# Clamped 8-bit quantised channel transform followed by covariance attention layer

A Trainium2 kernel in raw Bass, and a series of changes to it. Each change is traced through the code, then its result is given.

The first block applies ReLU to each sample, multiplies it by `u` in split parts, keeps per-channel maxima and minima, and stores `NL` samples in `p0_dram` while `RES` samples stay in `p_res`. The second block streams `p0_dram` back through the four tiles of `pt`; the vector engine quantises these tiles into bytes in `qt`, and those of `p_res` into `q_res`, the scalar engine sums it into `qsum` while copying it in place, and the sync engine stores it to `q_dram`. The weights are rescaled between those rounds. The last block loads `q_dram` into `q8`, converts it to `qr`, and works through chunks of columns for the covariance, the attention and the output. Counting semaphores such as `quantised`, `summed`, `q_stored` and `p_loaded` order the engines and the transfers.

## The inputs

The reference program's inputs, by name, type and shape:

~~~text
x: float32 [32, 256, 56, 56]
L0_conv_u: float32 [256, 256]
L0_conv_clampVal: float32 [256]
L1_conv_w_conv1: float32 [256, 256]
L1_conv_g1: float32 [256]
L1_conv_b1: float32 [256]
L1_conv_w_dr: float32 [128, 256]
L1_conv_b_dr: float32 [128]
L1_conv_g_dr: float32 [128]
L1_conv_be_dr: float32 [128]
L1_conv_g_row: float32 [128]
L1_conv_be_row: float32 [128]
L1_conv_w_row: float32 [128, 4, 128]
L1_conv_b_row: float32 [512]
L1_conv_w_fc: float32 [256, 512]
L1_conv_b_fc: float32 [256]
~~~

## The kernel

This version passes the check below. Parts that the changes do not touch are left out, as marked.

~~~python
from contextlib import ExitStack
import concourse.bass as bass
from concourse import mybir
from concourse.alu_op_type import AluOpType as ALU
ACT = mybir.ActivationFunctionType
F32 = mybir.dt.float32
F32R = mybir.dt.float32r
F16 = mybir.dt.float16
I8 = mybir.dt.int8
AX_X = mybir.AxisListType.X
AX_XY = mybir.AxisListType.XY
P = 128
BANK = 512
BN = 1.0 / (1.0 + 1e-5) ** 0.5
LEVELS = 255.0
HALF = 128.0
TOP = 2.0 ** 15
LIFT = 2.0 ** 14
TINY = 1e-20
def wait_from(eng, semaphore, value):
    if not (isinstance(value, int) and value <= 0):
        eng.wait_ge(semaphore, value)
def layer_kernel(nc, x, u, clamp, w1, g1, b1, wdr, b_dr, g_dr, be_dr, g_row, be_row,
                 w_row, b_row, w_fc, b_fc, out):
    N, C, HH, WW = x.shape
    M = HH * WW
    K = C // P
    J = w_row.shape[1]
    RES = 4
    NL = N - RES
    assert C == 2 * P and wdr.shape[0] == P and NL % 2 == 0 and NL // 2 >= 2 * RES + 3
    x_v = x.rearrange("n (k p) h w -> n p k (h w)", p=P)
    out_v = out.rearrange("n (k p) h w -> n p k (h w)", p=P)
    p0_dram = nc.dram_tensor("p0_scratch", [N, K, P, M], F32, kind="Internal").ap()
    p0_v = p0_dram.rearrange("n k p m -> n p k m")
    q_dram = nc.dram_tensor("q_scratch", [N, P, K, M], I8, kind="Internal").ap()
    with ExitStack() as ctx:
        def sb(name, shape, dt=F32, stack=ctx):
            return stack.enter_context(nc.sbuf_tensor(name, shape, dt))
        def ps(name, shape, stack):
            return stack.enter_context(nc.psum_tensor(name, shape, F32))
        def sem(name):
            return ctx.enter_context(nc.semaphore(name))
        u_sb = sb("u_sb", [P, K, C])
        w1_sb = sb("w1_sb", [P, K, C])
        wdr_sb = sb("wdr_sb", [P, C])
        wrow_sb = sb("wrow_sb", [P, J, P])
        wfc_sb = sb("wfc_sb", [P, K, J * P])
        cv = sb("cv", [P, K])
        ncv = sb("ncv", [P, K])
        g1_sb = sb("g1_sb", [P, K])
# ... lines 52 to 66 left out
        G = BANK // P
# ... lines 68 to 93 left out
        SUBS = 4
        S = M // SUBS
        SC = S // 2
# ... lines 97 to 101 left out
        PER = NL // RES
# ... lines 103 to 110 left out
        with ExitStack() as a:
# ... lines 112 to 122 left out
            def p_psum(k, m):
                return pp[:, k % 2, m, :, 0:SC]
            @block.sync
            def _(sp):
# ... lines 127 to 142 left out
                def load(n, turn, k):
                    sp.wait_ge(split_done, SUBS * (turn - 1) + k + 1)
                    sp.dma_start(xs[:, k], x_v[n, :, :, k * S:(k + 1) * S]).then_inc(x_loaded[k], 16)
                def store(n, k):
                    sp.wait_ge(p_ready, SUBS * n + k + 1)
                    sp.dma_start(p0_v[n, :, :, k * S:(k + 1) * S], po[k]).then_inc(p_stored[k], 16)
                def load_and_store(n_load, n_store, turn, first=False):
                    for k in range(SUBS):
                        load(n_load, turn, k)
                        if k > 0:
                            store(n_store, k - 1)
                        elif not first:
                            store(n_store - 1, SUBS - 1)
                def group(r, more):
                    load_and_store(PER * r + 1, PER * r, (PER + 1) * r + 1, first=True)
                    with sp.Fori(1, PER - 1) as s:
                        load_and_store(PER * r + s + 1, PER * r + s, (PER + 1) * r + s + 1)
                    load_and_store(NL + r, PER * r + PER - 1, (PER + 1) * r + PER)
                    if more:
                        load(PER * r + PER, (PER + 1) * r + PER + 1, 0)
                    store(PER * r + PER - 1, SUBS - 1)
                    if more:
                        for k in range(1, SUBS):
                            load(PER * r + PER, (PER + 1) * r + PER + 1, k)
# ... lines 167 to 170 left out
            def _(act):
                def sample(i):
                    for k in range(SUBS):
                        g = SUBS * i + k
                        act.wait_ge(x_loaded[k], 16 * (i + 1))
                        for m in range(K):
                            last = nc.scalar.activation(xs[:, k, m], xs[:, k, m], ACT.Relu,
                                                        accum_out=xsum[:, m, bass.ds(g, 1)])
                        last.then_inc(relu_done, 1)
                        wait_from(act, mm_done, K * (g - 1))
                        act.wait_ge(relu_done, g + 1)
                        nc.scalar.activation(xh[:, k % 2], xs[:, k], ACT.Copy).then_inc(high_done, 1)
                sample(0)
                with act.Fori(1, N) as i:
                    sample(i)
                for k in range(SUBS):
                    act.wait_ge(p_stored[k], 16 * NL + 16)
                act.wait_ge(params_loaded, 16 * (5 + 4 * K + 5))
                nc.scalar.activation(g1_sb[:], g1_sb[:], ACT.Copy, scale=BN)
                nc.scalar.activation(grow_sb[:], grow_sb[:], ACT.Copy, scale=BN / M)
                nc.scalar.activation(ncv[:], cv[:], ACT.Copy, scale=-1.0)
                for j in range(J):
                    nc.scalar.activation(wfc_t[:, j, 0, :], wrow_sb[:, j, :], ACT.Copy, scale=berow_sb[:, 0:1],
                                         accum_out=rconst[:, j:j + 1])
                nc.scalar.activation(gdr_sb[:], gdr_sb[:], ACT.Copy, scale=BN).then_inc(act_step, 1)
                act.wait_ge(act_step, 1)
                for k in range(K):
# ... lines 198 to 205 left out
            def _(pool):
# ... lines 207 to 211 left out
                def sample(i):
                    for k in range(SUBS):
                        g = SUBS * i + k
                        pool.wait_ge(high_done, g + 1)
                        wait_from(pool, mm_done, K * (g - 1))
                        nc.gpsimd.tensor_tensor(xl[:, k % 2], xs[:, k], xh[:, k % 2].bitcast(F32),
                                                ALU.subtract).then_inc(split_done, 1)
                sample(0)
                with pool.Fori(1, N) as i:
# ... lines 221 to 227 left out
                        def multiply(m, parts, first, final):
                            for n, (lhs, rhs) in enumerate(parts):
                                for c in range(2):
                                    last = nc.tensor.matmul(
                                        pp[:, k % 2, m, c, 0:SC], lhs, rhs[:, c * SC:(c + 1) * SC],
                                        start=first and n == 0, stop=final and n == len(parts) - 1)
                            return last
# ... lines 235 to 247 left out
            def _(dve):
                dve.wait_ge(u_loaded, 16)
                nc.vector.tensor_copy(uh[:], u_sb[:]).then_inc(u_split, 1)
                dve.wait_ge(u_split, 1)
                nc.vector.tensor_tensor(ul[:], u_sb[:], uh[:].bitcast(F32), ALU.subtract).then_inc(u_split, 1)
                def evacuate(g, k, target, last):
                    for m in range(K):
                        dve.wait_ge(mm_done, K * g + m + 1)
                        copy = nc.vector.tensor_scalar(target(m), p_psum(k, m), 0.0, None, ALU.add, ALU.max,
                                                       accum_out=pmax[:, m, bass.ds(g, 1)])
                        if m == K - 1 and last is not None:
                            copy.then_inc(last, 1)
                        nc.vector.tensor_reduce(pmin[:, m, bass.ds(g, 1)], p_psum(k, m), AX_XY,
                                                ALU.min).then_inc(psum_read, 1)
                def stored_sample(n, turn):
                    for k in range(SUBS):
                        dve.wait_ge(p_stored[k], 16 * n + 16)
                        evacuate(SUBS * turn + k, k,
                                 lambda m: po[k][:, m].rearrange("p (c s) -> p c s", c=2), p_ready)
                def resident_sample(r, turn):
                    for k in range(SUBS):
                        evacuate(SUBS * turn + k, k,
                                 lambda m: p_res[:, bass.ds(r, 1), m, k * S:(k + 1) * S].rearrange(
                                     "p o (c s) -> p (o c) s", c=2), None)
                for k in range(SUBS):
                    dve.sem_inc(p_stored[k], 16)
# ... lines 274 to 276 left out
                    resident_sample(r, (PER + 1) * r + PER)
        TILES = 2 * K
        PAIRS = NL // 2
        p_loaded = [sem(f"p_loaded{t}") for t in range(TILES)]
        q_stored = [sem(f"q_stored{s}") for s in range(2)]
        mean_done, shift_done = sem("mean_done"), sem("shift_done")
        res_quantised, res_summed = sem("res_quantised"), sem("res_summed")
        res_stored = [sem(f"res_stored{k}") for k in range(K)]
        quantised, summed = sem("quantised"), sem("summed")
        turned, turned_read = sem("turned"), sem("turned_read")
        scaled_w, scaled_v, abs_done = sem("scaled_w"), sem("scaled_v"), sem("abs_done")
        sums_done, parts_made, weights_done = sem("sums_done"), sem("parts_made"), sem("weights_done")
        rows_made, rows_spread = sem("rows_made"), sem("rows_spread")
        with ExitStack() as b:
            pt = sb("pt", [P, TILES, M], stack=b)
            qt = sb("qt", [P, 2, K, M], I8, stack=b)
            q_res = sb("q_res", [P, K, M], I8, stack=b)
            qa = sb("qa", [P, K], stack=b)
            qb = sb("qb", [P, K], stack=b)
            lo = sb("lo", [P, K], stack=b)
            hi = sb("hi", [P, K], stack=b)
            same = sb("same", [P, K], stack=b)
            ud32, w32, v32 = u_t, w1u_t, wdrg_t
            absw, absv = w1_sb, wdr_sb[:].rearrange("p (k o) -> p k o", k=K)
            absu = u_sb
            diags = wfc_sb[:, 0, 0:3 * P].rearrange("p (n c) -> p n c", n=3)
            row_diags = wfc_sb[:, 1].rearrange("p (n c) -> p n c", n=2 * K)
            scaled_u = u_sb
            shift_ps = ps("shift_ps", [P, BANK], b)
            spread_ps = ps("spread_ps", [P, BANK], b)
            shift, sum_w, plain_bh, sum_v, sum_u = (shift_ps[:, n * K:(n + 1) * K] for n in range(5))
            u_ps = ps("u_ps", [P, K, C], b)
            w1_ps = ps("w1_ps", [P, K, C], b)
            w1u_ps = ps("w1u_ps", [P, K, C], b)
            wdr_ps = ps("wdr_ps", [P, BANK], b)
            wfc_ps = ps("wfc_ps", [P, J, K, P], b)
            rows_ps = u_ps
            block = b.enter_context(nc.Block())
            @block.sync
            def _(sp):
                for k in range(SUBS):
                    sp.wait_ge(p_stored[k], 16 * NL + 16)
                for t in range(TILES):
                    sp.dma_start(pt[:, t], p0_dram[t // K, t % K]).then_inc(p_loaded[t], 16)
                def pair(n, more=True, resident=None):
                    for t in range(TILES):
                        if t % K == K - 1:
                            sp.wait_ge(summed, K * n + t + 1)
                        elif more:
                            sp.wait_ge(quantised, K * n + t + 1)
                        if more:
                            sp.dma_start(pt[:, t], p0_dram[n + 2 + t // K, t % K]).then_inc(p_loaded[t], 16)
                        if t % K == K - 1:
                            sp.dma_start(q_dram[n + t // K], qt[:, t // K]).then_inc(q_stored[t // K], 16)
                            if resident is not None and t == K - 1:
                                i, h = resident
                                sp.dma_start(q_dram[i + NL, :, h], q_res[:, h]).then_inc(res_stored[h], 16)
                pair(0)
                with sp.Fori(0, RES) as i:
                    for h in range(2):
                        pair(4 * i + 2 * h + 2, resident=(i, h))
                with sp.Fori(4 * RES + 2, NL - 2, 2) as n:
                    pair(n)
                pair(NL - 2, more=False)
                for s in range(2):
                    sp.wait_ge(q_stored[s], 16 * PAIRS)
                    sp.wait_ge(res_stored[s], 16 * RES)
            @block.tensor
            def _(pe):
                pe.wait_ge(scaled, 1)
                for k in range(K):
                    for m in range(K):
# ... lines 349 to 374 left out
                for m in range(K):
                    for weights, column, out_sums in ((absw, ones[:, 0:1], sum_w), (w1g_t, None, plain_bh),
                                                      (absu, ones[:, 0:1], sum_u)):
                        for k in range(K):
                            last = nc.tensor.matmul(out_sums[:, m:m + 1], weights[:, k, m * P:(m + 1) * P],
                                                    mn[:, k:k + 1] if column is None else column,
                                                    start=k == 0, stop=k == K - 1)
                last.then_inc(sums_done, 1)
# ... lines 383 to 389 left out
                                            stop=k == K - 1)
                last.then_inc(sums_done, 1)
                pe.wait_ge(parts_made, 1)
                nc.tensor.matmul(spread_ps[:, 0:3 * P], ones[:], diags.rearrange("p n c -> p (n c)"),
                                 start=True, stop=True).then_inc(sums_done, 1)
            @block.scalar
            def _(act):
                act.wait_ge(turned, 1)
                nc.scalar.activation(w1g_t[:], w1_ps[:], ACT.Copy).then_inc(turned_read, 1)
                nc.scalar.activation(u_t[:], u_ps[:], ACT.Copy)
                nc.scalar.activation(wdrg_t[:], wdr_ps[:, 0:K * P].rearrange("p (k o) -> p k o", k=K), ACT.Copy)
                act.wait_ge(turned, 2)
                nc.scalar.activation(wfc_t[:], wfc_ps[:], ACT.Copy)
                def resident_tile(i, h):
                    act.wait_ge(res_quantised, K * i + h + 1)
                    nc.scalar.activation(q_res[:, h], q_res[:, h], ACT.Copy,
                                         accum_out=qsum[:, h, bass.ds(i + NL, 1)]).then_inc(res_summed, 1)
                def two_samples(p):
                    for t in range(TILES):
                        act.wait_ge(quantised, TILES * p + t + 1)
                        nc.scalar.activation(qt[:, t // K, t % K], qt[:, t // K, t % K], ACT.Copy,
                                             accum_out=qsum[:, t % K, bass.ds(2 * p + t // K, 1)]
                                             ).then_inc(summed, 1)
                def round_of_pairs(i):
                    for h in range(2):
                        resident_tile(i, h)
                        two_samples(2 * i + h + 1)
                two_samples(0)
                act.wait_ge(turned, 3)
                nc.scalar.activation(w1u_t[:], w1u_ps[:], ACT.Copy).then_inc(turned_read, 1)
                resident_tile(0, 0)
                two_samples(1)
                act.wait_ge(scaled_w, 1)
                nc.scalar.activation(absu[:], ud32[:], ACT.Abs)
                nc.scalar.activation(absw[:], w32[:], ACT.Abs).then_inc(abs_done, 1)
                resident_tile(0, 1)
# ... lines 426 to 433 left out
            def _(dve):
                steps = [0]
                def settle(ins):
                    steps[0] += 1
                    ins.then_inc(vec_step, 1)
                    dve.wait_ge(vec_step, steps[0])
                dve.wait_ge(relu_done, SUBS * N)
                settle(nc.vector.tensor_reduce(mn[:], xsum[:], AX_X, ALU.add))
                nc.vector.tensor_scalar(mn[:], mn[:], 1.0 / (N * M), None, ALU.mult).then_inc(mean_done, 1)
                nc.vector.tensor_reduce(hi[:], pmax[:], AX_X, ALU.max)
                settle(nc.vector.tensor_reduce(lo[:], pmin[:], AX_X, ALU.min))
                dve.wait_ge(shift_done, 1)
                nc.vector.tensor_tensor(hi[:], hi[:], shift, ALU.subtract)
                settle(nc.vector.tensor_tensor(lo[:], lo[:], shift, ALU.subtract))
                dve.wait_ge(scaled, 1)
                for ext in (hi, lo):
                    settle(nc.vector.tensor_tensor(ext[:], ext[:], ncv[:], ALU.max))
                    settle(nc.vector.tensor_tensor(ext[:], ext[:], cv[:], ALU.min))
                settle(nc.vector.tensor_tensor(hi[:], hi[:], lo[:], ALU.subtract))
                settle(nc.vector.tensor_scalar(same[:], hi[:], 0.0, None, ALU.is_equal))
                nc.vector.tensor_scalar(inv[:], hi[:], 1.0 / LEVELS, None, ALU.mult)
                settle(nc.vector.tensor_tensor(hi[:], hi[:], same[:], ALU.add))
                settle(nc.vector.reciprocal(hi[:], hi[:]))
                nc.vector.tensor_tensor(lo[:], lo[:], shift, ALU.add)
                settle(nc.vector.tensor_scalar(qa[:], hi[:], LEVELS, None, ALU.mult))
                settle(nc.vector.tensor_tensor(qb[:], lo[:], qa[:], ALU.mult))
                settle(nc.vector.tensor_scalar(qb[:], qb[:], -1.0, -HALF, ALU.mult, ALU.add))
                def two_samples(i):
                    for t in range(TILES):
                        dve.wait_ge(p_loaded[t], 16 * (i + 1))
                        if t % K == 0:
                            wait_from(dve, q_stored[t // K], 16 * i)
                        nc.vector.tensor_scalar(qt[:, t // K, t % K], pt[:, t], qa[:, t % K:t % K + 1],
                                                qb[:, t % K:t % K + 1], ALU.mult, ALU.add).then_inc(quantised, 1)
                def resident_tile(i, h):
                    wait_from(dve, res_stored[h], 16 * i)
                    nc.vector.tensor_scalar(q_res[:, h:h + 1], p_res[:, bass.ds(i, 1), h], qa[:, h:h + 1],
                                            qb[:, h:h + 1], ALU.mult, ALU.add).then_inc(res_quantised, 1)
                def round_of_pairs(i):
                    for h in range(2):
                        resident_tile(i, h)
                        two_samples(2 * i + h + 1)
                two_samples(0)
                dve.wait_ge(turned_read, 2)
                for k in range(K):
                    nc.vector.tensor_scalar(ud32[:, k], u_t[:, k], inv[:, k:k + 1], None, ALU.mult)
                    last = nc.vector.tensor_scalar(w32[:, k], w1u_t[:, k], inv[:, k:k + 1], None, ALU.mult)
                last.then_inc(scaled_w, 1)
                resident_tile(0, 0)
                two_samples(1)
                dve.wait_ge(sums_done, 1)
                settle(nc.vector.tensor_tensor(bh, b1_sb[:], plain_bh, ALU.add))
                settle(nc.vector.tensor_scalar(abs_bh, bh, -1.0, None, ALU.mult))
                settle(nc.vector.tensor_tensor(abs_bh, abs_bh, bh, ALU.max))
                settle(nc.vector.scalar_tensor_tensor(out=s_inv[:], in0=sum_w, scalar=LEVELS, in1=abs_bh,
                                                      op0=ALU.mult, op1=ALU.add))
                settle(nc.vector.tensor_scalar(s_inv[:], s_inv[:], TINY, 1.0 / TOP, ALU.max, ALU.mult))
                nc.vector.reciprocal(s_h[:], s_inv[:])
                settle(nc.vector.tensor_scalar(scale_cy[:, :, 0], sum_u, TINY, 1.0 / HALF, ALU.max, ALU.mult))
                settle(nc.vector.reciprocal(s_y[:], scale_cy[:, :, 0]))
                for n, v in enumerate((s_h, s_y)):
                    for m in range(K):
                        last = nc.vector.tensor_scalar(row_diags[:, K * n + m], ident[:], v[:, m:m + 1], None,
                                                       ALU.mult)
                last.then_inc(rows_made, 1)
                for k in range(K):
                    last = nc.vector.tensor_scalar(v32[:, k], wdrg_t[:, k], s_inv[:, k:k + 1], None, ALU.mult)
                last.then_inc(scaled_v, 1)
                settle(nc.vector.tensor_scalar(abs_bd[:, 0:1], bd[:], -1.0, None, ALU.mult))
                nc.vector.tensor_tensor(abs_bd[:, 0:1], abs_bd[:, 0:1], bd[:], ALU.max)
                resident_tile(0, 1)
# ... lines 505 to 511 left out
                settle(nc.vector.tensor_copy(udh[:], scaled_u[:]))
                nc.vector.tensor_tensor(wl[:], w32[:], wh[:], ALU.subtract)
                nc.vector.tensor_tensor(udl[:], scaled_u[:], udh[:], ALU.subtract)
                dve.wait_ge(sums_done, 2)
                settle(nc.vector.scalar_tensor_tensor(out=t_inv[:, 0:1], in0=sum_v[:, 0:1], scalar=TOP,
# ... lines 517 to 520 left out
                for n, v in enumerate((t_d, tb_d, t_inv)):
                    last = nc.vector.tensor_scalar(diags[:, n], ident[:], v[:, 0:1], None, ALU.mult)
                last.then_inc(parts_made, 1)
                nc.vector.tensor_tensor(row_scale[:, 0:1], grow_sb[:], t_inv[:, 0:1], ALU.mult)
# ... lines 525 to 529 left out
                settle(nc.vector.tensor_copy(vh[:], v32[:]))
                nc.vector.tensor_tensor(vl[:], v32[:], vh[:], ALU.subtract)
                for t in range(G):
                    nc.vector.tensor_copy(nb[:, t], spread_ps[:, P:2 * P])
# ... lines 534 to 544 left out
        CH = -(-M // BANK)
# ... lines 546 to 549 left out
        LEAD = 2
        Y_LAG = 4
        assert LEAD + Y_LAG < CH
        q_loaded = [sem(f"q_loaded{a}") for a in range(2)]
        out_stored = [sem(f"out_stored{a}") for a in range(2)]
        mean_q, constant_done, bias_done = sem("mean_q"), sem("constant_done"), sem("bias_done")
        q_converted, z_done, z_read = sem("q_converted"), sem("z_done"), sem("z_read")
        hh_done, h_split, d_done, d_read = sem("hh_done"), sem("h_split"), sem("d_done"), sem("d_read")
        gh_done, g_split, cov_done, cov_read = sem("gh_done"), sem("g_split"), sem("cov_done"), sem("cov_read")
        hl_copied, diag_done, spread_done = sem("hl_copied"), sem("diag_done"), sem("spread_done")
        cov_centred, r_summed, r_done = sem("cov_centred"), sem("r_summed"), sem("r_done")
        weighted_done = sem("weighted_done")
        logits_done, att_done, attb_done = sem("logits_done"), sem("att_done"), sem("attb_done")
        y_done, y_free = sem("y_done"), sem("y_free")
        with ExitStack() as c_:
            def cb(name, shape, dt=F32):
                return sb(name, shape, dt, stack=c_)
            q8 = cb("q8", [P, 2, K, M], I8)
            qr = cb("qr", [P, 2, K, M], F16)
            h32 = cb("h32", [P, 2, K, BANK])
            hh = cb("hh", [P, 2, K, BANK], F16)
            hl = cb("hl", [P, 2, K, BANK], F16)
            g32 = cb("g32", [P, G, P])
            gg = cb("gg", [P, 2, G, 2 * P + 2], F16)
            yo = cb("yo", [P, 2, K, M])
            sb_h = cb("sb_h", [P, K])
            hl_sb = cb("hl_sb", [P, P])
            a_sb = cb("a_sb", [P, P])
            s_sb = cb("s_sb", [P, 1])
            dg = cb("dg", [P, P])
            cov_sb = cb("cov_sb", [P, P])
            prod = cb("prod", [P, J, P])
            r0 = cb("r0", [P, J])
            r = cb("r", [P, J])
            weighted = cb("weighted", [P, K, P])
            att = cb("att", [P, K])
            att_cy = cb("att_cy", [P, K, 2])
            cy = scale_cy[:, :, 1]
            z_ps = ps("z_ps", [P, K, BANK], c_)
# ... lines 589 to 593 left out
            def phases(eng, phase):
                phase(0, 0)
                phase(0, 1)
                with eng.Fori(1, N // 2 - 1) as i:
                    phase(i, 0)
                    phase(i, 1)
                phase(N // 2 - 1, 0)
                phase(N // 2 - 1, 1)
                phase(N // 2, 0)
                phase(N // 2, 1)
            def exists(r2, a, back=0, ahead=0):
                first, final = (r2, r2) if isinstance(r2, int) else (1, N // 2 - 2)
                n = 2 * first + a - back + ahead
                n_last = 2 * final + a - back + ahead
                assert (n >= 0) == (n_last >= 0) and (n < N) == (n_last < N)
                return 0 <= n < N
            def first_chunk(r2, a):
                return 2 * CH * r2 + CH * a
            def has(r2, a, s, lag):
                return exists(r2, a, back=-((s - lag) // CH))
            def columns(c):
                return slice(starts[c], starts[c] + widths[c])
            def output_chunk(r2, a, s):
                return first_chunk(r2, a) - CH + s - Y_LAG, 1 - a if s >= Y_LAG else a, (s - Y_LAG) % CH
            @block.sync
            def _(sp):
                def load(n, r2, a):
                    sp.dma_start(q8[:, a], q_dram[n]).then_inc(q_loaded[a], 16)
                load(0, 0, 0)
                load(1, 0, 1)
                def store(n, a, first, end):
                    part = slice(starts[first], starts[end - 1] + widths[end - 1])
                    sp.wait_ge(y_free, K + K * (CH * n + end))
                    sp.dma_start(out_v[n, :, :, part], yo[:, a, :, part]).then_inc(out_stored[a], 16)
                def phase(r2, a):
                    if exists(r2, a, back=1) and exists(r2, a, ahead=1):
                        sp.wait_ge(q_converted, first_chunk(r2, a))
                        load(2 * r2 + a + 1, r2 + a, 1 - a)
                    if exists(r2, a, back=2) and exists(r2, a, back=1):
                        store(2 * r2 + a - 2, a, 0, CH)
# ... lines 634 to 640 left out
            def _(pe):
                pe.wait_ge(mean_q, 1)
                for m in range(K):
                    for k in range(K):
# ... lines 645 to 654 left out
                def phase(r2, a):
                    for s in range(CH):
                        g = first_chunk(r2, a) + s
                        if exists(r2, a):
                            w = widths[s]
                            pe.wait_ge(q_converted, g + 1)
                            for m in range(K):
                                wait_from(pe, z_read, K * (g - 1) + m + 1)
# ... lines 663 to 722 left out
            def _(act):
# ... lines 724 to 727 left out
                def phase(r2, a):
                    for s in range(CH):
                        g = first_chunk(r2, a) + s
                        if exists(r2, a):
# ... lines 732 to 739 left out
                            nc.scalar.activation(hh[:, par, :, 0:w], h32[:, par, :, 0:w],
                                                 ACT.Copy).then_inc(hh_done, 1)
                        n = 2 * r2 + a
                        if s == Y_LAG and exists(r2, a, back=1):
                            act.wait_ge(logits_done, n)
                            act.wait_ge(y_free, K + K * (first_chunk(r2, a) - CH))
# ... lines 746 to 750 left out
                            for m in range(K):
                                last = nc.scalar.activation(att_cy[:, m], scale_cy[:, m], ACT.Copy,
                                                            scale=att[:, m:m + 1])
                            last.then_inc(attb_done, 1)
                            act.wait_ge(attb_done, n)
                            act.wait_ge(out_stored[1 - a], 16 * (r2 + a))
                        if has(r2, a, s, CH + Y_LAG):
                            o, slot, c = output_chunk(r2, a, s)
                            for m in range(K):
                                act.wait_ge(y_done, K * o + m + 1)
                                nc.scalar.activation(yo[:, slot, m, columns(c)], y_ps[:, m, 0:widths[c]],
                                                     ACT.Identity, scale=att_cy[:, m, 0:1],
                                                     bias=att_cy[:, m, 1:2]).then_inc(y_free, 1)
                phases(act, phase)
            @block.vector
            def _(dve):
                steps = [0]
                def settle(ins):
                    steps[0] += 1
                    ins.then_inc(prepare_step, 1)
                    dve.wait_ge(prepare_step, steps[0])
                dve.wait_ge(summed, TILES * PAIRS)
                dve.wait_ge(res_summed, K * RES)
                def convert(a, c):
                    nc.vector.tensor_copy(qr[:, a, :, columns(c)], q8[:, a, :, columns(c)]).then_inc(q_converted, 1)
                settle(nc.vector.tensor_reduce(mq, qsum[:], AX_X, ALU.add))
                nc.vector.tensor_scalar(mq, mq, 1.0 / (N * M), None, ALU.mult).then_inc(mean_q, 1)
                nc.vector.memset(gg[:], 1.0)
                dve.wait_ge(constant_done, 1)
                nc.vector.tensor_tensor(cy, mn[:], ch_ps[:, 0:K], ALU.subtract).then_inc(constant_done, 1)
                dve.wait_ge(q_loaded[0], 16)
                for c in range(LEAD):
                    convert(0, c)
                dve.wait_ge(constant_done, 3)
                settle(nc.vector.tensor_tensor(bh, b1_sb[:], cov_ps[:, 0:K], ALU.add))
                nc.vector.tensor_tensor(sb_h[:], s_h[:], bh, ALU.mult).then_inc(bias_done, 1)
                def phase(r2, a):
                    n = 2 * r2 + a
                    for s in range(CH):
                        g = first_chunk(r2, a) + s
                        par = (CH * a + s) % 2
                        if s == 1 and exists(r2, a, back=1):
                            dve.wait_ge(cov_done, first_chunk(r2, a))
                            nc.vector.tensor_copy(hl_sb[:], cov_ps[:, P:2 * P]).then_inc(hl_copied, 1)
# ... lines 795 to 797 left out
                            dve.wait_ge(hl_copied, n)
                            nc.vector.tensor_tensor(a_sb[:], cov_ps[:, 0:P], hl_sb[:], ALU.add).then_inc(cov_read, 1)
                        if has(r2, a, s, 1):
                            dw = widths[(s - 1) % CH]
                            dt, dq = -(-dw // P), min(P, dw)
                            dve.wait_ge(d_done, g)
                            nc.vector.scalar_tensor_tensor(out=g32[0:dq, 0:dt], in0=d_ps[0:dq, 1 - par, 0:dt],
                                                           scalar=1.0 / LIFT, in1=nb[0:dq, 0:dt], op0=ALU.mult,
                                                           op1=ALU.max).then_inc(d_read, 1)
                            dve.wait_ge(d_read, g)
                            wait_from(dve, cov_done, g - 2)
                            nc.vector.tensor_copy(gg[0:dq, 1 - par, 0:dt, 0:P], g32[0:dq, 0:dt]).then_inc(gh_done, 1)
                            dve.wait_ge(gh_done, g)
                            nc.vector.tensor_tensor(gg[0:dq, 1 - par, 0:dt, P:2 * P], g32[0:dq, 0:dt],
                                                    gg[0:dq, 1 - par, 0:dt, 0:P], ALU.subtract).then_inc(g_split, 1)
                        if exists(r2, a):
                            w = widths[s]
                            dve.wait_ge(hh_done, g + 1)
                            nc.vector.tensor_tensor(hl[:, par, :, 0:w], h32[:, par, :, 0:w], hh[:, par, :, 0:w],
                                                    ALU.subtract).then_inc(h_split, 1)
                        if s == 2 and exists(r2, a, back=1):
                            dve.wait_ge(spread_done, n)
                            dve.wait_ge(cov_read, n)
                            nc.vector.scalar_tensor_tensor(out=a_sb[:], in0=ch_ps[:, P:2 * P], scalar=s_sb[:, 0:1],
                                                           in1=a_sb[:], op0=ALU.mult,
                                                           op1=ALU.add).then_inc(cov_centred, 1)
                            dve.wait_ge(cov_centred, 2 * n - 1)
                            nc.vector.tensor_tensor(cov_sb[:], ch_ps[:, 0:P], a_sb[:],
                                                    ALU.add).then_inc(cov_centred, 1)
                            dve.wait_ge(cov_centred, 2 * n)
                            for j in range(J):
# ... lines 829 to 832 left out
                            dve.wait_ge(r_summed, n)
                            nc.vector.tensor_tensor(r[:], r0[:], rconst[:], ALU.add).then_inc(r_done, 1)
                        if s == 3 and exists(r2, a, back=1):
                            dve.wait_ge(r_done, n)
# ... lines 837 to 839 left out
                            for j in range(1, J):
                                dve.wait_ge(weighted_done, J * (n - 1) + j)
                                nc.vector.scalar_tensor_tensor(
                                    out=weighted[:], in0=wfc_t[:, j], scalar=r[:, j:j + 1], in1=weighted[:],
                                    op0=ALU.mult, op1=ALU.add).then_inc(weighted_done, 1)
                        if has(r2, a, s, -LEAD):
                            c = (s + LEAD) % CH
# ... lines 847 to 852 left out
_INS = ["x", "L0_conv_u", "L0_conv_clampVal", "L1_conv_w_conv1", "L1_conv_g1", "L1_conv_b1", "L1_conv_w_dr",
        "L1_conv_b_dr", "L1_conv_g_dr", "L1_conv_be_dr", "L1_conv_g_row", "L1_conv_be_row", "L1_conv_w_row",
        "L1_conv_b_row", "L1_conv_w_fc", "L1_conv_b_fc"]
def kernel(**inputs):
# ... lines 857 to 862 left out
    for name in _INS:
        a = _np.ascontiguousarray(inputs[name])
        arrays[f"in_{name}_dram"] = a
        args.append(nc.dram_tensor(f"in_{name}_dram", a.shape, _mybir.dt.from_np(a.dtype), kind="ExternalInput").ap())
    shape = inputs["x"].shape
    args.append(nc.dram_tensor("out_0_dram", shape, _mybir.dt.float32, kind="ExternalOutput").ap())
# ... lines 869 to 872 left out
~~~

## The check

Each version is built for the chip and then run in the instruction-level simulator with its race detector on. The run must end, and the outputs must be finite and agree with the reference within bounds. A version can fail by a data race (a PSUM bank conflict among them), a semaphore race, a deadlock, NaN or inf, wrong values, a read of memory that it has not written, or a refusal by the build. The simulator fills memory that was never written with NaN and refuses most reads of bytes that still belong to an earlier tile.

## Change 1, to the kernel above

This one passes the check and is taken as given; a later change starts from it.

~~~diff
--- before.py
+++ after.py
@@ -6,7 +6,7 @@
 F32 = mybir.dt.float32
 F32R = mybir.dt.float32r
 F16 = mybir.dt.float16
-I8 = mybir.dt.int8
+U8 = mybir.dt.uint8
 AX_X = mybir.AxisListType.X
 AX_XY = mybir.AxisListType.XY
 P = 128
@@ -33,7 +33,7 @@
     out_v = out.rearrange("n (k p) h w -> n p k (h w)", p=P)
     p0_dram = nc.dram_tensor("p0_scratch", [N, K, P, M], F32, kind="Internal").ap()
     p0_v = p0_dram.rearrange("n k p m -> n p k m")
-    q_dram = nc.dram_tensor("q_scratch", [N, P, K, M], I8, kind="Internal").ap()
+    q_dram = nc.dram_tensor("q_scratch", [N, P, K, M], U8, kind="Internal").ap()
     with ExitStack() as ctx:
         def sb(name, shape, dt=F32, stack=ctx):
             return stack.enter_context(nc.sbuf_tensor(name, shape, dt))
@@ -289,10 +289,9 @@
         rows_made, rows_spread = sem("rows_made"), sem("rows_spread")
         with ExitStack() as b:
             pt = sb("pt", [P, TILES, M], stack=b)
-            qt = sb("qt", [P, 2, K, M], I8, stack=b)
-            q_res = sb("q_res", [P, K, M], I8, stack=b)
+            qt = sb("qt", [P, 2, K, M], U8, stack=b)
+            q_res = sb("q_res", [P, K, M], U8, stack=b)
             qa = sb("qa", [P, K], stack=b)
-            qb = sb("qb", [P, K], stack=b)
             lo = sb("lo", [P, K], stack=b)
             hi = sb("hi", [P, K], stack=b)
             same = sb("same", [P, K], stack=b)
@@ -456,19 +455,17 @@
                 settle(nc.vector.reciprocal(hi[:], hi[:]))
                 nc.vector.tensor_tensor(lo[:], lo[:], shift, ALU.add)
                 settle(nc.vector.tensor_scalar(qa[:], hi[:], LEVELS, None, ALU.mult))
-                settle(nc.vector.tensor_tensor(qb[:], lo[:], qa[:], ALU.mult))
-                settle(nc.vector.tensor_scalar(qb[:], qb[:], -1.0, -HALF, ALU.mult, ALU.add))
                 def two_samples(i):
                     for t in range(TILES):
                         dve.wait_ge(p_loaded[t], 16 * (i + 1))
                         if t % K == 0:
                             wait_from(dve, q_stored[t // K], 16 * i)
-                        nc.vector.tensor_scalar(qt[:, t // K, t % K], pt[:, t], qa[:, t % K:t % K + 1],
-                                                qb[:, t % K:t % K + 1], ALU.mult, ALU.add).then_inc(quantised, 1)
+                        nc.vector.tensor_scalar(qt[:, t // K, t % K], pt[:, t], lo[:, t % K:t % K + 1],
+                                                qa[:, t % K:t % K + 1], ALU.subtract, ALU.mult).then_inc(quantised, 1)
                 def resident_tile(i, h):
                     wait_from(dve, res_stored[h], 16 * i)
-                    nc.vector.tensor_scalar(q_res[:, h:h + 1], p_res[:, bass.ds(i, 1), h], qa[:, h:h + 1],
-                                            qb[:, h:h + 1], ALU.mult, ALU.add).then_inc(res_quantised, 1)
+                    nc.vector.tensor_scalar(q_res[:, h:h + 1], p_res[:, bass.ds(i, 1), h], lo[:, h:h + 1],
+                                            qa[:, h:h + 1], ALU.subtract, ALU.mult).then_inc(res_quantised, 1)
                 def round_of_pairs(i):
                     for h in range(2):
                         resident_tile(i, h)
@@ -564,7 +561,7 @@
         with ExitStack() as c_:
             def cb(name, shape, dt=F32):
                 return sb(name, shape, dt, stack=c_)
-            q8 = cb("q8", [P, 2, K, M], I8)
+            q8 = cb("q8", [P, 2, K, M], U8)
             qr = cb("qr", [P, 2, K, M], F16)
             h32 = cb("h32", [P, 2, K, BANK])
             hh = cb("hh", [P, 2, K, BANK], F16)
~~~

## Change 2, to the kernel above

~~~diff
--- before.py
+++ after.py
@@ -291,6 +291,7 @@
             pt = sb("pt", [P, TILES, M], stack=b)
             qt = sb("qt", [P, 2, K, M], I8, stack=b)
             q_res = sb("q_res", [P, K, M], I8, stack=b)
+            unused = sb("unused", [P, M], I8, stack=b)
             qa = sb("qa", [P, K], stack=b)
             qb = sb("qb", [P, K], stack=b)
             lo = sb("lo", [P, K], stack=b)
@@ -320,17 +321,16 @@
                     sp.dma_start(pt[:, t], p0_dram[t // K, t % K]).then_inc(p_loaded[t], 16)
                 def pair(n, more=True, resident=None):
                     for t in range(TILES):
-                        if t % K == K - 1:
-                            sp.wait_ge(summed, K * n + t + 1)
-                        elif more:
+                        if more or t % K == K - 1:
                             sp.wait_ge(quantised, K * n + t + 1)
                         if more:
                             sp.dma_start(pt[:, t], p0_dram[n + 2 + t // K, t % K]).then_inc(p_loaded[t], 16)
+                        if resident is not None and t == 0:
+                            i, h = resident
+                            sp.wait_ge(res_quantised, K * i + h + 1)
+                            sp.dma_start(q_dram[i + NL, :, h], q_res[:, h]).then_inc(res_stored[h], 16)
                         if t % K == K - 1:
                             sp.dma_start(q_dram[n + t // K], qt[:, t // K]).then_inc(q_stored[t // K], 16)
-                            if resident is not None and t == K - 1:
-                                i, h = resident
-                                sp.dma_start(q_dram[i + NL, :, h], q_res[:, h]).then_inc(res_stored[h], 16)
                 pair(0)
                 with sp.Fori(0, RES) as i:
                     for h in range(2):
@@ -402,12 +402,12 @@
                 nc.scalar.activation(wfc_t[:], wfc_ps[:], ACT.Copy)
                 def resident_tile(i, h):
                     act.wait_ge(res_quantised, K * i + h + 1)
-                    nc.scalar.activation(q_res[:, h], q_res[:, h], ACT.Copy,
+                    nc.scalar.activation(unused[:], q_res[:, h], ACT.Copy,
                                          accum_out=qsum[:, h, bass.ds(i + NL, 1)]).then_inc(res_summed, 1)
                 def two_samples(p):
                     for t in range(TILES):
                         act.wait_ge(quantised, TILES * p + t + 1)
-                        nc.scalar.activation(qt[:, t // K, t % K], qt[:, t // K, t % K], ACT.Copy,
+                        nc.scalar.activation(unused[:], qt[:, t // K, t % K], ACT.Copy,
                                              accum_out=qsum[:, t % K, bass.ds(2 * p + t // K, 1)]
                                              ).then_inc(summed, 1)
                 def round_of_pairs(i):
@@ -463,10 +463,12 @@
                         dve.wait_ge(p_loaded[t], 16 * (i + 1))
                         if t % K == 0:
                             wait_from(dve, q_stored[t // K], 16 * i)
+                        wait_from(dve, summed, TILES * (i - 1) + t + 1)
                         nc.vector.tensor_scalar(qt[:, t // K, t % K], pt[:, t], qa[:, t % K:t % K + 1],
                                                 qb[:, t % K:t % K + 1], ALU.mult, ALU.add).then_inc(quantised, 1)
                 def resident_tile(i, h):
                     wait_from(dve, res_stored[h], 16 * i)
+                    wait_from(dve, res_summed, K * (i - 1) + h + 1)
                     nc.vector.tensor_scalar(q_res[:, h:h + 1], p_res[:, bass.ds(i, 1), h], qa[:, h:h + 1],
                                             qb[:, h:h + 1], ALU.mult, ALU.add).then_inc(res_quantised, 1)
                 def round_of_pairs(i):
~~~

The change sends the summing pass's output to a new buffer `unused`, starts the stores of `qt` and `q_res` after quantising, and adds waits on `summed` and `res_summed` before requantising. Two things are to be checked: whether each store's `quantised` or `res_quantised` count covers the bytes it reads, and whether each rewrite of `qt` and `q_res` follows both the store and the sum of the old contents.

`K` is 2 and `TILES` is 4. Round i of the vector engine's `two_samples` raises `quantised` from 4i to 4i + 4, and `pair(n)` serves round n / 2. The `qt` stores wait for K * n + 2 and K * n + 4, which cover both tiles of each slot; `K * i + h + 1` on `res_quantised` covers `q_res[:, h]`.

Before tile t is rewritten in round i, `q_stored` has reached 16 * i and `summed` has reached TILES * (i - 1) + t + 1, the count of the old tile's sum. `res_stored` and `res_summed` do the same for `q_res`. Both places hold.

`unused` is one [P, M] buffer. In the scalar engine's `two_samples(0)`, tile 0 waits for `quantised` 1 and writes all of it; tile 1 waits for `quantised` 2 and writes all of it again. That count is raised without `summed`, since the vector engine's new wait is skipped in round 0. No semaphore orders the two writes, which is a race. A chip would not be harmed: nothing reads `unused`, and the Trainium skill, "TensorE: Matmul & The Clock Gate", calls this queue strict FIFO.

Verdict: it fails with a data race.

Result: the version failed with a data race.

~~~text
RaceCondition: Single-core race (core 0)
WRITE(unused) without proper synchronization with prior op WRITE(unused) which is Activation instruction #405, but this WRITE is only synchronized with Activation instructions through #400.
Prior Instruction I-1533 : ACT Activation wait:S[quantised]>=1 out=[dt.int8@unused_set:[[3136, 128], [1, 3136]], dt.float32@qsum_set:[[64, 128], [1, 1]]] in=[dt.int8@qt_set:[[12544, 128], [1, 3136]], 0, 1, 0] func=ActivationFunctionType.Copy  update:S[summed]++1
Current Instruction I-1535 : ACT Activation wait:S[quantised]>=2 out=[dt.int8@unused_set:[[3136, 128], [1, 3136]], dt.float32@qsum_set+32:[[64, 128], [1, 1]]] in=[dt.int8@qt_set+3136:[[12544, 128], [1, 3136]], 0, 1, 0] func=ActivationFunctionType.Copy  update:S[summed]++1
~~~

## Change 3, on top of change 1

~~~diff
--- before.py
+++ after.py
@@ -14,6 +14,7 @@
 BN = 1.0 / (1.0 + 1e-5) ** 0.5
 LEVELS = 255.0
 HALF = 128.0
+MAGIC = 2.0 ** 23
 TOP = 2.0 ** 15
 LIFT = 2.0 ** 14
 TINY = 1e-20
@@ -769,9 +770,10 @@
                 dve.wait_ge(summed, TILES * PAIRS)
                 dve.wait_ge(res_summed, K * RES)
                 def convert(a, c):
-                    nc.vector.tensor_copy(qr[:, a, :, columns(c)], q8[:, a, :, columns(c)]).then_inc(q_converted, 1)
+                    nc.vector.tensor_scalar(qr[:, a, :, columns(c)], q8[:, a, :, columns(c)], HALF, None,
+                                            ALU.subtract).then_inc(q_converted, 1)
                 settle(nc.vector.tensor_reduce(mq, qsum[:], AX_X, ALU.add))
-                nc.vector.tensor_scalar(mq, mq, 1.0 / (N * M), None, ALU.mult).then_inc(mean_q, 1)
+                nc.vector.tensor_scalar(mq, mq, 1.0 / (N * M), HALF, ALU.mult, ALU.subtract).then_inc(mean_q, 1)
                 nc.vector.memset(gg[:], 1.0)
                 dve.wait_ge(constant_done, 1)
                 nc.vector.tensor_tensor(cy, mn[:], ch_ps[:, 0:K], ALU.subtract).then_inc(constant_done, 1)
~~~

The change subtracts `HALF` from the unsigned bytes in `convert` and from the mean `mq`, and defines a constant `MAGIC`. Two things are to be checked: whether `qr` receives the signed difference exactly when the source `q8` is `U8` and the target `F16`, and whether `mq` is lowered by the same amount, after its scaling, so that the terms built from it match `qr`.

After quantising, `q8` holds whole numbers from 0 to 255. `convert` reads them into the vector engine, whose arithmetic is fp32, subtracts `HALF`, which is 128.0, and writes whole numbers from -128 to 127. `F16` represents every integer of that size exactly, so `qr` receives the signed difference without rounding. Every printed conversion goes through this one function, and it still carries a single `.then_inc(q_converted, 1)`, so the counts that the sync and tensor engines wait for are unchanged.

`mq` is first the settled sum of `qsum`, taken over the unsigned bytes. The next instruction applies its two operations in order: `ALU.mult` by `1.0 / (N * M)`, then `ALU.subtract` of `HALF`. The result is the unsigned mean minus 128, which is the mean of the values in `qr`. It is still one instruction that raises `mean_q`, so `pe.wait_ge(mean_q, 1)` admits only the lowered mean. `qr` and `mq` move by the same 128 and their difference is that of the version it starts from. `MAGIC` is defined and enters no instruction.

Verdict: it passes the check.

Result: the version passed the check.

## Change 4, to the kernel above

~~~diff
--- before.py
+++ after.py
@@ -291,6 +291,7 @@
             pt = sb("pt", [P, TILES, M], stack=b)
             qt = sb("qt", [P, 2, K, M], I8, stack=b)
             q_res = sb("q_res", [P, K, M], I8, stack=b)
+            unused = sb("unused", [P, M], I8, stack=b)
             qa = sb("qa", [P, K], stack=b)
             qb = sb("qb", [P, K], stack=b)
             lo = sb("lo", [P, K], stack=b)
@@ -320,9 +321,7 @@
                     sp.dma_start(pt[:, t], p0_dram[t // K, t % K]).then_inc(p_loaded[t], 16)
                 def pair(n, more=True, resident=None):
                     for t in range(TILES):
-                        if t % K == K - 1:
-                            sp.wait_ge(summed, K * n + t + 1)
-                        elif more:
+                        if more or t % K == K - 1:
                             sp.wait_ge(quantised, K * n + t + 1)
                         if more:
                             sp.dma_start(pt[:, t], p0_dram[n + 2 + t // K, t % K]).then_inc(p_loaded[t], 16)
@@ -407,7 +406,7 @@
                 def two_samples(p):
                     for t in range(TILES):
                         act.wait_ge(quantised, TILES * p + t + 1)
-                        nc.scalar.activation(qt[:, t // K, t % K], qt[:, t // K, t % K], ACT.Copy,
+                        nc.scalar.activation(unused[:], qt[:, t // K, t % K], ACT.Copy,
                                              accum_out=qsum[:, t % K, bass.ds(2 * p + t // K, 1)]
                                              ).then_inc(summed, 1)
                 def round_of_pairs(i):
@@ -463,10 +462,12 @@
                         dve.wait_ge(p_loaded[t], 16 * (i + 1))
                         if t % K == 0:
                             wait_from(dve, q_stored[t // K], 16 * i)
+                        wait_from(dve, summed, TILES * (i - 1) + t + 1)
                         nc.vector.tensor_scalar(qt[:, t // K, t % K], pt[:, t], qa[:, t % K:t % K + 1],
                                                 qb[:, t % K:t % K + 1], ALU.mult, ALU.add).then_inc(quantised, 1)
                 def resident_tile(i, h):
                     wait_from(dve, res_stored[h], 16 * i)
+                    wait_from(dve, res_summed, K * (i - 1) + h + 1)
                     nc.vector.tensor_scalar(q_res[:, h:h + 1], p_res[:, bass.ds(i, 1), h], qa[:, h:h + 1],
                                             qb[:, h:h + 1], ALU.mult, ALU.add).then_inc(res_quantised, 1)
                 def round_of_pairs(i):
~~~

The change sends the pair tiles' summing output to a new buffer `unused`, makes `pair` wait on `quantised` instead of `summed`, and adds waits on `summed` and `res_summed` before requantising. Two things are to be checked: whether each rewrite of `qt` follows its store and its sum, and whether the store of `q_res` in `pair` is ordered after the in-place activation in `resident_tile`.

The vector engine rewrites tile t in round i after `q_stored[t // K]` reaches 16 * i and `summed` reaches TILES * (i - 1) + t + 1. The first shows the store of round i - 1 has landed, the second that its sum is finished. The first place holds.

For `q_res`, the scalar engine's `resident_tile` still copies `q_res[:, h]` in place and raises `res_summed`. In `pair` the store now follows only a `quantised` count, raised by the vector engine, so nothing orders it after that copy. This is a fault, but it first arises in `pair(2, ...)`, behind round 0.

Round 0 already breaks. The scalar engine's `two_samples(0)` writes the whole of the single buffer `unused` for tile 0 after `quantised` 1, and again for tile 1 after `quantised` 2. In round 0 the vector engine's wait on `summed` has a value of 0 or less and is skipped, so that second count says nothing about the first write, and the scalar engine waits on no `summed`. The two writes race. Nothing reads `unused`, so on a chip this one does no harm.

Verdict: it fails with a data race.

Result: the version failed with a data race.

~~~text
RaceCondition: Single-core race (core 0)
WRITE(unused) without proper synchronization with prior op WRITE(unused) which is Activation instruction #405, but this WRITE is only synchronized with Activation instructions through #400.
Prior Instruction I-1525 : ACT Activation wait:S[quantised]>=1 out=[dt.int8@unused_set:[[3136, 128], [1, 3136]], dt.float32@qsum_set:[[64, 128], [1, 1]]] in=[dt.int8@qt_set:[[12544, 128], [1, 3136]], 0, 1, 0] func=ActivationFunctionType.Copy  update:S[summed]++1
Current Instruction I-1527 : ACT Activation wait:S[quantised]>=2 out=[dt.int8@unused_set:[[3136, 128], [1, 3136]], dt.float32@qsum_set+32:[[64, 128], [1, 1]]] in=[dt.int8@qt_set+3136:[[12544, 128], [1, 3136]], 0, 1, 0] func=ActivationFunctionType.Copy  update:S[summed]++1
~~~

## Change 5, to the kernel above

~~~diff
--- before.py
+++ after.py
@@ -320,17 +320,16 @@
                     sp.dma_start(pt[:, t], p0_dram[t // K, t % K]).then_inc(p_loaded[t], 16)
                 def pair(n, more=True, resident=None):
                     for t in range(TILES):
-                        if t % K == K - 1:
-                            sp.wait_ge(summed, K * n + t + 1)
-                        elif more:
+                        if more or t % K == K - 1:
                             sp.wait_ge(quantised, K * n + t + 1)
                         if more:
                             sp.dma_start(pt[:, t], p0_dram[n + 2 + t // K, t % K]).then_inc(p_loaded[t], 16)
+                        if resident is not None and t == 0:
+                            i, h = resident
+                            sp.wait_ge(res_quantised, K * i + h + 1)
+                            sp.dma_start(q_dram[i + NL, :, h], q_res[:, h]).then_inc(res_stored[h], 16)
                         if t % K == K - 1:
                             sp.dma_start(q_dram[n + t // K], qt[:, t // K]).then_inc(q_stored[t // K], 16)
-                            if resident is not None and t == K - 1:
-                                i, h = resident
-                                sp.dma_start(q_dram[i + NL, :, h], q_res[:, h]).then_inc(res_stored[h], 16)
                 pair(0)
                 with sp.Fori(0, RES) as i:
                     for h in range(2):
~~~

The change makes `pair` wait on `quantised` instead of `summed`, and moves the store of `q_res` to the first tile behind a wait on `res_quantised`. Two things are to be checked: whether the stores of `qt` and `q_res` are ordered against the scalar engine's in-place activations, and whether `q_stored` and `res_stored` alone keep the vector engine from rewriting those buffers before they are summed.

In `pair(0)` the sync engine reaches t = 1, waits for `quantised` K * 0 + 1 + 1 = 2, and starts the store of `qt[:, 0]`. The scalar engine's `two_samples(0)` waits for `quantised` 1 and then writes `qt[:, 0, 0]` in place, raising `summed`. Both are released by the vector engine, and `pair` no longer waits on `summed` anywhere. The store may read tile 0 before, during or after the copy, so the read races with that write. The `q_res` store has the same fault: it and the in-place copy wait for the same `res_quantised` count.

At the second place the vector engine's `two_samples` waits only on `p_loaded` and `q_stored`, and `resident_tile` only on `res_stored`. For a rewrite all three reach their counts through transfers now gated by quantising, so neither function shows that the old contents were summed. That is a further fault.

The store in `pair(0)` is met first, because a rewrite of `qt` needs that store's `q_stored`, and `q_res` is first stored in `pair(2, ...)`. The copy returns the values it read, so that first race alone would not alter the stored bytes on a chip.

Verdict: it fails with a data race.

Result: the version failed with a data race.

~~~text
RaceCondition: Single-core race (core 0)
READ(qt) without proper synchronization with prior op WRITE(qt) which is Activation instruction #405, but this READ is only synchronized with Activation instructions through #400. The current op is SDMA packets on HWDGE queue of SP (qSPDynamicHW) engines 0,1,2,3,4,5,6,7,8,9,10,11,12,13,14,15 (#265 on engine 0).
Prior Instruction I-1533 : ACT Activation wait:S[quantised]>=1 out=[dt.int8@qt_set:[[12544, 128], [1, 3136]], dt.float32@qsum_set:[[64, 128], [1, 1]]] in=[dt.int8@qt_set:[[12544, 128], [1, 3136]], 0, 1, 0] func=ActivationFunctionType.Copy  update:S[summed]++1
[cut]
~~~

## Change 6, to the kernel above

~~~diff
--- before.py
+++ after.py
@@ -291,6 +291,7 @@
             pt = sb("pt", [P, TILES, M], stack=b)
             qt = sb("qt", [P, 2, K, M], I8, stack=b)
             q_res = sb("q_res", [P, K, M], I8, stack=b)
+            unused = sb("unused", [P, M], I8, stack=b)
             qa = sb("qa", [P, K], stack=b)
             qb = sb("qb", [P, K], stack=b)
             lo = sb("lo", [P, K], stack=b)
@@ -320,13 +321,11 @@
                     sp.dma_start(pt[:, t], p0_dram[t // K, t % K]).then_inc(p_loaded[t], 16)
                 def pair(n, more=True, resident=None):
                     for t in range(TILES):
+                        if more:
+                            sp.wait_ge(quantised, K * n + t + 1)
+                            sp.dma_start(pt[:, t], p0_dram[n + 2 + t // K, t % K]).then_inc(p_loaded[t], 16)
                         if t % K == K - 1:
                             sp.wait_ge(summed, K * n + t + 1)
-                        elif more:
-                            sp.wait_ge(quantised, K * n + t + 1)
-                        if more:
-                            sp.dma_start(pt[:, t], p0_dram[n + 2 + t // K, t % K]).then_inc(p_loaded[t], 16)
-                        if t % K == K - 1:
                             sp.dma_start(q_dram[n + t // K], qt[:, t // K]).then_inc(q_stored[t // K], 16)
                             if resident is not None and t == K - 1:
                                 i, h = resident
~~~

The change makes every refill of `pt` in `pair` wait on `quantised`, leaves the wait on `summed` before the stores only, and allocates a buffer `unused` that nothing accesses. Two things are to be checked: whether `quantised` alone shows that the last reader of `pt[:, t]` has finished, and whether the stores of `qt` and `q_res` still follow the in-place activations on those buffers.

The only printed reader of `pt[:, t]` is the quantising `tensor_scalar` in the vector engine's `two_samples`, which raises `quantised` when it completes. With `K` 2 and `TILES` 4, round i makes tile t the increment 4i + t + 1, and `pair(n)` serves n = 2i, so `K * n + t + 1` is that same number. The scalar engine's sum reads `qt`, not `pt`, so `summed` is not needed for the refill.

The stores at t = 1 and t = 3 still follow `summed` K * n + 2 and K * n + 4, raised by the in-place copies of both tiles of the slot. For `q_res`, n = 4i + 2h + 2 makes K * n + 2 the second tile of `two_samples(2 * i + h + 1)`, which the scalar engine issues behind `resident_tile(i, h)`. The Trainium skill, "PSUM — Partial Sum Buffer", gives that queue as strict FIFO and its updates as firing on completion.

`unused` adds M bytes per partition to the 22M of `pt`, `qt` and `q_res`. The first block fills `p_res` too, 32M at four bytes a value, so with the second block's 23M beside it the two take 55M, 172,480 bytes, and the other tensors, about 37,000 bytes, fit in the rest of the about 208 KiB.

Verdict: it passes the check.

Result: the version passed the check.
